# A change to a kernel

A Trainium2 kernel in raw Bass. Each change is traced through the code before it is run; then its result is given, and at the end why.

## The inputs

From the reference program:

~~~python
kernel_name = 'mk_xattn_ffn_d4_seqx_r8_e48c22'
~~~

The reference program's inputs, by name, type and shape:

~~~text
x: float32 [128, 64, 128]
ctx_1024: float32 [128, 64, 128]
mask_Bx1xSxS2_ff0: float32 [128, 1, 64, 64]
mask_SxS2_bk1: bool [64, 64]
L0_xattn_w_q: float32 [128, 128]
L0_xattn_w_k: float32 [128, 128]
L0_xattn_w_v: float32 [128, 128]
L0_xattn_w_o: float32 [128, 128]
L0_ffn_W: float32 [128, 128]
L0_ffn_Wp: float32 [32, 128]
L0_ffn_bp: float32 [32]
L0_ffn_sim: float32 [32, 4]
L0_ffn_temp: float32 [1]
L0_ffn_Wd0: float32 [1, 128]
L0_ffn_Wu0: float32 [128, 1]
L0_ffn_Wd1: float32 [2, 128]
L0_ffn_Wu1: float32 [128, 2]
L0_ffn_Wd2: float32 [4, 128]
L0_ffn_Wu2: float32 [128, 4]
L0_ffn_Wd3: float32 [8, 128]
L0_ffn_Wu3: float32 [128, 8]
L1_xattn_Wq: float32 [128, 128]
L1_xattn_Wk: float32 [128, 128]
L1_xattn_Wv: float32 [128, 128]
L1_xattn_bv: float32 [128]
L1_xattn_Wo: float32 [128, 128]
L1_xattn_bo: float32 [128]
L1_ffn_gate_w: float32 [16, 128]
L1_ffn_w1: float32 [16, 128, 64]
L1_ffn_w3: float32 [16, 128, 64]
L1_ffn_w2: float32 [16, 64, 128]
L2_xattn_wo_w: float32 [128, 128]
L2_xattn_wo_b: float32 [128]
L2_ffn_W_r: float32 [128, 128]
L2_ffn_W_k: float32 [128, 128]
L2_ffn_W_v: float32 [128, 128]
L2_ffn_mu_r: float32 [128]
L2_ffn_mu_k: float32 [128]
L3_xattn_Wq: float32 [128, 128]
L3_xattn_bq: float32 [128]
L3_xattn_Wk: float32 [128, 128]
L3_xattn_bk: float32 [128]
L3_xattn_Wv: float32 [128, 128]
L3_xattn_bv: float32 [128]
L3_xattn_Wo: float32 [128, 128]
L3_xattn_bo: float32 [128]
L3_ffn_wqkv: float32 [2, 128, 1536]
L3_ffn_q_scale: float32 [2, 64]
L3_ffn_k_scale: float32 [2, 64]
L3_ffn_wo: float32 [2, 512, 128]
L3_ffn_ln_g: float32 [2, 128]
L3_ffn_ln_b: float32 [2, 128]
L3_ffn_w1: float32 [2, 128, 682]
L3_ffn_b1: float32 [2, 682]
L3_ffn_w2: float32 [2, 341, 128]
L3_ffn_b2: float32 [2, 128]
~~~

## The kernel

This version passes the check below. Parts that the changes do not touch are left out, as marked.

~~~python
from contextlib import ExitStack
import numpy as np
import concourse.bass as bass
from concourse import mybir
F32 = mybir.dt.float32
ACT = mybir.ActivationFunctionType
ALU = mybir.AluOpType
AX = mybir.AxisListType.X
P = 128
S = 64
NSEQ = 128
TILES = NSEQ * S // P
GT = 4
GROUPS = TILES // GT
GTOK = GT * P
GSEQ = GTOK // S
HEADS = 16
HD = P // HEADS
PAIRS = HEADS // 2
RG = 2
RH = HEADS // RG
RP = P // RG
VC = HD + 1
# ... lines 24 to 31 left out
LHEADS, LD, LPAIRS = 8, 64, 4
INNER = LHEADS * LD
HALF = LD // 2
DEPTH = 2
HID = 341
HC = [(c * P, min(P, HID - c * P)) for c in range((HID + P - 1) // P)]
GROUP_SIGNALS = """
gated_v biased fetched qk_copied p_scaled bias_added a_in_psum added blended bn_done c_loaded chain damped exp_ready expo_ready g_in_psum gated
gates_in_psum gates_ready gates_t_ready gelu_done hidden_in_psum k_in_psum k_placed
kt_ready l_newton l_root l_squared ln_ready logit_ready lv_in_psum m_loaded max_ready
mixed newton norm_ready norms o_ready ot_in_psum ot_ready picked products pt_ready pt_low
q_in_psum qk_in_psum qk_turned qt_ready r0_ready rec_ready relu_done r_in_psum root_steps rotated
route_in_psum router_copied scored shift_loaded shifted sig silu_done squared summed carried
sums_ready times_up top_ready turned unit v_copied v_done v_even v_in_psum v_odd var_ready
weighted x_norm_ready xt_in_psum xt_ready y_done y_ready""".split()
NEG = -(2.0 ** 100)
class Signal:
    def __init__(self, sem):
        self.sem, self.base, self.per, self.ahead = sem, 0, 0, 0
    def opens(self, per, ahead=0):
        self.per, self.ahead = per, ahead
    def closes(self, groups):
        self.base += self.per * groups + self.ahead
        self.per = self.ahead = 0
    def at(self, g, k):
        return g * self.per + (self.base + k)
def build_program(nc, w, x_in, ctx_t, mask_l2, mask_l3, out):
    with ExitStack() as ctx:
        def sb(name, shape, dt=F32):
            return ctx.enter_context(nc.sbuf_tensor(name, shape, dt))
        signals = {}
        def signal(name, per=0, ahead=0):
            if name not in signals:
                assert per == 0 or name in GROUP_SIGNALS, name
                signals[name] = Signal(ctx.enter_context(nc.semaphore(name)))
            signals[name].opens(per, ahead)
            return signals[name]
        def close_stage(groups=GROUPS):
# ... lines 70 to 77 left out
        attn_w = {n: sb("w_" + n, [P, P]) for n in (
            "L0_q", "L0_k", "L0_v", "L0_o", "L1_q", "L1_k", "L1_v", "L1_o", "L2_o",
            "L3_q", "L3_k", "L3_v", "L3_o")}
        row_bias = {n: sb("b_" + n, [P, P]) for n in ("L1_o", "L2_o", "L3_o")}
        col_bias = {n: sb("b_" + n, [P, 1]) for n in ("L1_v", "L3_v", "L3_q", "L3_k")}
# ... lines 83 to 87 left out
        kblk = [sb(f"kblk{i}", [P, RH, GTOK]) for i in range(2)]
# ... lines 89 to 93 left out
        x_norm_t = sb("x_norm_t", [P, GTOK])
# ... lines 95 to 110 left out
        wide = [t[:, :, :].rearrange("p a b -> p (a b)")[:, i * GTOK:(i + 1) * GTOK]
# ... lines 112 to 150 left out
        ps_s = ctx.enter_context(nc.psum_tensor("ps_s", [P, 4, 512], F32))
        ps_scores = [ps_s[:, 2 * i:2 * i + 2, :] for i in range(2)]
        ps_pt = ctx.enter_context(nc.psum_tensor("ps_pt", [P, 2, 512], F32))
        ps_o = ctx.enter_context(nc.psum_tensor("ps_o", [P, 512], F32))
        ps_pj = ctx.enter_context(nc.psum_tensor("ps_pj", [P, 512], F32))
        carried = signal("carried", GT)
        loaded = signal("loaded")
        loaded_late = signal("loaded_late")
        zeroed = signal("zeroed")
        marked = signal("marked")
        drawn = signal("drawn")
        blanked = [signal("blanked0"), signal("blanked1")]
        picks_32 = probs[0][:, :, :].rearrange("p h k -> p (h k)")
# ... lines 164 to 170 stand in the diff
        late_loads += [(w_low[n][:, :], w["low_" + n]) for n in ("W", "Wp", "sim", "bp", "temp")]
        late_loads += [(w_route[:, 0:PROJ], w["low_WpT"]), (w_route[:, PROJ + NLR:ROUTE], w["low_Wd"]),
                       (w_up[0:RSUM, :], w["low_Wu"]), (w_gate[:, :], w["moe_gate"]), (w_1[:, :, :], w["moe_1"]),
                       (w_3[:, :, :], w["moe_3"]), (w_2[:, :, :], w["moe_2"])]
        late_loads += [(w_mix[n][:, :], w["mix_" + n]) for n in "rkv"]
        late_loads += [(mu[n][:, :], w["mu_" + n]) for n in "rk"]
        late_loads += [(rot_base[:, :, :], w["rot"]), (rot_scale[:, :, :, :], w["rot_scale"])]
        for l in range(DEPTH):
            late_loads += [(w_qkv[l][:, :], w["wqkv"][l]), (w_lo[l][:, :, :], w["lo"][l]),
# ... lines 180 to 182 left out
        def zero_keys_and_values(eng, i):
            blank = blanked[i]
            eng.memset(v2[i][:, :, :, :, :], 0.0).then_inc(blank.sem, 1)
            for j in range(2):
                eng.wait_ge(blank.sem, 1 + j)
# ... lines 188 to 204 stand in the diff
                    dve.memset(row_bias[n][:, :], 0.0).then_inc(zeroed.sem, 1)
                dve.memset(ones[:, :], 1.0).then_inc(zeroed.sem, 1)
                dve.memset(minus_half[:, :], -0.5).then_inc(marked.sem, 1)
                dve.memset(w_up[:, :], 0.0).then_inc(zeroed.sem, 1)
                dve.memset(gates[:, :, :], 0.0).then_inc(zeroed.sem, 1)
                zero_keys_and_values(dve, 0)
                for part_, s in zip(x_chunks, x_loaded):
                    dve.wait_ge(s.sem, 16)
                    for t in range(part_.start, part_.stop):
                        dve.bn_stats(stats_all[:, t, :], x[:, t, :]).then_inc(carried.sem, 1)
                dve.wait_ge(loaded.sem, 16 * len(loads))
                dve.tensor_scalar(masks["L3"][:, :], mask_l3_in[:, :], -NEG, NEG, ALU.mult, ALU.add)\
                   .then_inc(marked.sem, 1)
                dve.wait_ge(drawn.sem, 14)
                for to, of in ((ident_16, ident), (masks["L1"], mask_l1_sb), (masks["causal"], causal)):
                    dve.tensor_copy(to[:, :], of[:, :]).then_inc(marked.sem, 1)
                dve.tensor_copy(pick_expert[:, :, :].rearrange("p c i -> p (c i)"), picks_32).then_inc(marked.sem, 1)
            @block.gpsimd
            def _(pool):
                zero_keys_and_values(pool, 1)
                pool.wait_ge(blanked[1].sem, 4)
# ... lines 226 to 229 left out
                pool.affine_select(out=ident[:, :], in_=ident[:, :], compare_op=ALU.not_equal, fill=1.0,
                                   base=0, pattern=[[-1, P]], channel_multiplier=1).then_inc(drawn.sem, 1)
                pool.wait_ge(drawn.sem, 2)
                pool.memset(mask_l1_sb[:, :], 0.0).then_inc(drawn.sem, 1)
                for b in range(2):
                    rows = mask_l1_sb[b * S:(b + 1) * S, :]
                    pool.wait_ge(drawn.sem, 3 + 2 * b)
                    pool.affine_select(out=rows, in_=rows, compare_op=ALU.is_gt, fill=NEG,
                                       base=0, pattern=[[-1, S]], channel_multiplier=1)\
# ... lines 239 to 243 left out
                for b in range(2):
                    rows = causal[b * S:(b + 1) * S, :]
                    pool.wait_ge(drawn.sem, 8 + b)
                    pool.affine_select(out=rows, in_=rows, compare_op=ALU.is_ge, fill=NEG,
                                       base=0, pattern=[[-1, S]], channel_multiplier=1)\
# ... lines 249 to 253 left out
                for k in range(3):
                    pool.affine_select(out=picks, in_=picks, compare_op=ALU.not_equal, fill=1.0, base=-EXPERTS * k,
                                       pattern=[[-2, EC], [-1, 2], [0, INTER]], channel_multiplier=1)\
# ... lines 257 to 262 stand in the diff
        pe_turn = signal("pe_turn")
        bn_done = signal("bn_done")
        var_ready = signal("var_ready")
# ... lines 266 to 270 left out
        xt_ready = signal("xt_ready")
        added = signal("added")
        chain_all = signal("chain_all")
        roots_all = signal("roots_all")
        def open_front(added_per, norm=True, root_on_pool=False, carry=False):
            for s, per in ((xt_in_psum, 1), (xt_ready, 1), (added, added_per)):
# ... lines 277 to 289 left out
        def tile_stats(dve, g, u, shifted=None):
            rows = tile_of(g, u) if shifted is None else shifted[:, u, :]
            dve.bn_stats(bn[:, u, :], rows).then_inc(bn_done.sem, 1)
# ... lines 293 to 296 left out
        def variance(dve, g):
            dve.wait_ge(bn_done.sem, bn_done.at(g, GT))
            dve.tensor_tensor(mean[:, :], bn[:, :, 1], bn[:, :, 4], ALU.add).then_inc(bn_done.sem, 1)
            dve.tensor_tensor(mean_gap[:, :], bn[:, :, 1], bn[:, :, 4], ALU.subtract)\
               .then_inc(bn_done.sem, 1)
            dve.tensor_tensor(dev[:, :], bn[:, :, 2], bn[:, :, 5], ALU.add).then_inc(bn_done.sem, 1)
            dve.wait_ge(bn_done.sem, bn_done.at(g, GT + 3))
            dve.tensor_scalar(mean[:, :], mean[:, :], 0.5, None, ALU.mult).then_inc(bn_done.sem, 1)
# ... lines 305 to 371 left out
        def root_act(act, g):
# ... lines 373 to 376 left out
            act.activation(r0[:, :], var_log[:, :], ACT.Exp, scale=-0.5).then_inc(r0_ready.sem, 1)
# ... lines 378 to 401 left out
        def has(g):
            return not isinstance(g, int) or 0 <= g < GROUPS
        def wait_past(eng, s, g, k):
# ... lines 405 to 411 stand in the diff
            masked = mask_per_seq is not None
            open_front(GT, norm=False, carry=True)
            c_loaded = signal("c_loaded", 16)
            m_loaded = signal("m_loaded", 64 if masked else 0)
            k_placed = signal("k_placed", 16 * HEADS)
            k_in_psum = signal("k_in_psum", 1 if project else 0)
            kt_ready = signal("kt_ready", 1 if project else 0)
# ... lines 419 to 421 left out
            q_in_psum = signal("q_in_psum", 1 if project else 0)
            qt_ready = signal("qt_ready", 1 if project else 0)
# ... lines 424 to 426 left out
            exp_ready = signal("exp_ready", GT)
# ... lines 428 to 435 left out
            bias_added = signal("bias_added", 1 if bv is not None else 0)
            bias_made = signal("bias_made_" + name)
            q_signal = qt_ready if project else xt_ready
# ... lines 439 to 444 stand in the diff
                @block.sync
                def _(sp):
                    def load(g, par):
                        wait_past(sp, v_in_psum, g - 1, 0)
                        sp.sem_inc(sp_turn.sem, 1)
                        wait_past(sp, c_loaded, g, 0)
                        sp.sem_inc(sp_turn.sem, 1)
                        src = ctx_t[:, bass.ds(g * GTOK, GTOK)].rearrange("p (b k) -> p b k", k=S)
                        sp.dma_start(ci[par][:, :, 0, :], src).then_inc(c_loaded.sem, 16)
                        if masked:
                            wait_past(sp, scored, g - 1, 0)
                            sp.sem_inc(sp_turn.sem, 1)
                            wait_past(sp, m_loaded, g, 0)
                            sp.sem_inc(sp_turn.sem, 1)
                            for c in range(RG):
                                for b in range(2):
                                    sp.dma_start(mask2[par][c * S:(c + 1) * S, :, b, :],
                                                 mask_per_seq[b * S:(b + 1) * S, bass.ds(g * GT, GT), :])\
                                      .then_inc(m_loaded.sem, 16)
                    def place_keys(g, par):
                        if project:
                            sp.wait_ge(kt_ready.sem, kt_ready.at(g, 1))
                            sp.sem_inc(sp_turn.sem, 1)
                        else:
                            sp.wait_ge(c_loaded.sem, c_loaded.at(g, 16))
                            sp.sem_inc(sp_turn.sem, 1)
                            wait_past(sp, k_placed, g, 0)
                            sp.sem_inc(sp_turn.sem, 1)
                        wait_past(sp, scored, g - 1, 0)
                        sp.sem_inc(sp_turn.sem, 1)
                        src = k_t[:, :] if project else ci[par][:, :, 0, :]
                        for h in range(HEADS):
                            rows = slice(h * HD, (h + 1) * HD)
                            dst = kblk[par][rows, h % RH, :]
                            if not project:
                                dst = dst.rearrange("p (b k) -> p b k", k=S)
                            sp.dma_start(dst, src[rows]).then_inc(k_placed.sem, 16)
                    def body(g, par):
                        if has(g + 2):
                            if not project:
# ... lines 485 to 494 stand in the diff
                        pool.wait_ge(x_norm_ready.sem, x_norm_ready.at(g, GT))
                        pool.sem_inc(pool_turn.sem, 1)
                        rows = x[:, bass.ds(g * GT, GT), :]
                        pool.tensor_tensor(rows, rows, out_bias[name][:, :].unsqueeze(1).broadcast_to([P, GT, P]),
                                           ALU.add).then_inc(bias_added.sem, 1)
                    pool.wait_ge(bias_made.sem, 3)
                    run_pipeline(pool, body, 0)
                @block.vector
                def _(dve):
                    def values_even(g, par):
                        dve.wait_ge(v_in_psum.sem, v_in_psum.at(g, 1))
                        wait_past(dve, summed, g - 1, 0)
                        src = ps_pj[0:S, :].rearrange("p (b r d) -> p b r d", b=GSEQ, d=HD)
                        dve.tensor_copy(v2[par][0:S, :, :, 0, 0:HD], src).then_inc(v_even.sem, 1)
# ... lines 509 to 517 left out
                    def divide(g, u):
# ... lines 519 to 522 left out
                        dve.reciprocal(inverse, accumulated[:, :, HD]).then_inc(rec_ready.sem, 1)
# ... lines 524 to 527 left out
                    def add_residual(g, u):
                        if u == 0 and bv is not None:
                            dve.wait_ge(bias_added.sem, bias_added.at(g, 1))
# ... lines 531 to 533 left out
                        if relu:
                            dve.scalar_tensor_tensor(out=rows, in0=projected, scalar=0.0, in1=rows, op0=ALU.max,
                                                     op1=ALU.add).then_inc(added.sem, 1)
# ... lines 537 to 587 left out
                    if bv is not None:
                        dve.tensor_copy(o[:, :, :].rearrange("p h d -> p (h d)"), bv[:, 0:1].broadcast_to([P, P]))\
                           .then_inc(bias_made.sem, 1)
                    run_pipeline(dve, body, 2)
                @block.scalar
# ... lines 593 to 599 stand in the diff
                        if bk is None:
                            act.activation(k_t[:, :], ps_pj[:, :], ACT.Copy).then_inc(kt_ready.sem, 1)
                        else:
                            act.activation(k_t[:, :], ps_pj[:, :], ACT.Identity, bias=bk[:, 0:1])\
                               .then_inc(kt_ready.sem, 1)
                    def values_odd(g, par):
                        act.wait_ge(v_in_psum.sem, v_in_psum.at(g, 1))
                        wait_past(act, summed, g - 1, 0)
                        src = ps_pj[S:P, :].rearrange("p (b r d) -> p b r d", b=GSEQ, d=HD)
                        act.activation(v2[par][S:P, :, :, 1, 0:HD], src, ACT.Copy).then_inc(v_odd.sem, 1)
                    def x_transposed(g, par):
                        act.wait_ge(xt_in_psum.sem, xt_in_psum.at(g, 1))
                        if project:
                            wait_past(act, q_in_psum, g, 0)
                            act.activation(x_norm_t[:, :], ps_pj[:, :], ACT.Copy).then_inc(xt_ready.sem, 1)
                        else:
                            wait_past(act, scored, g - 1, 0)
                            act.activation(q_t[par][:, :], ps_pj[:, :], ACT.Copy).then_inc(xt_ready.sem, 1)
                    def queries(g, par):
# ... lines 619 to 622 left out
                        if bq is None:
                            act.activation(q_t[par][:, :], ps_pj[:, :], ACT.Copy).then_inc(qt_ready.sem, 1)
# ... lines 625 to 627 left out
                    def exponentials(g, u):
                        act.wait_ge(shifted.sem, shifted.at(g, u + 1))
                        p = probs[u % 2][:, :, :]
                        act.activation(p, p, ACT.Exp, scale=scale).then_inc(exp_ready.sem, 1)
                    def copy_turned(g, u):
                        act.wait_ge(turned.sem, turned.at(g, u + 1))
                        wait_past(act, summed, g, u)
                        act.activation(probs_t[:, :, :], ps_pt[:, :, :].rearrange("p a (r t) -> p (a r) t", t=P),
                                       ACT.Copy).then_inc(pt_ready.sem, 1)
                    def o_transposed(g, u):
                        act.wait_ge(ot_in_psum.sem, ot_in_psum.at(g, u + 1))
                        wait_past(act, y_ready, g, u)
                        act.activation(o_t[:, :], ps_pt[:, 0, 0:P], ACT.Copy).then_inc(ot_ready.sem, 1)
# ... lines 641 to 671 left out
                    if bv is not None:
                        act.wait_ge(bias_made.sem, 2)
                        act.activation(out_bias[name][:, :], projected, ACT.Copy).then_inc(bias_made.sem, 1)
                    run_pipeline(act, body, 2)
# ... lines 676 to 681 stand in the diff
                            pe.wait_ge(c_loaded.sem, c_loaded.at(g, 16))
                            pe.matmul(ps_pj[:, :], wk[:, :], ci[par][:, :, 0, :], start=True, stop=True)\
                              .then_inc(k_in_psum.sem, 1)
                    def turn_x(g):
                        if project:
                            pe.wait_ge(kt_ready.sem, kt_ready.at(g, 1))
                        transpose_x(pe, g)
                    def project_q(g):
                        if not project:
                            return
                        pe.wait_ge(xt_ready.sem, xt_ready.at(g, 1))
                        pe.matmul(ps_pj[:, :], wq[:, :], x_norm_t[:, :], start=True, stop=True)\
                          .then_inc(q_in_psum.sem, 1)
                    def project_v(g, par):
                        pe.wait_ge(c_loaded.sem, c_loaded.at(g, 16))
# ... lines 697 to 702 left out
                    def scores(g, u, par):
                        if u == 0:
                            pe.wait_ge(q_signal.sem, q_signal.at(g, 1))
                            pe.wait_ge(k_placed.sem, k_placed.at(g, 16 * HEADS))
# ... lines 707 to 710 left out
                        bank = ps_scores[u % 2]
                        plain = mask is None and not masked
                        for c in range(0 if plain else RG):
                            rows = slice(c * RP, (c + 1) * RP)
                            for b in range(2):
                                dst = bank[b * S:(b + 1) * S, c, :]
# ... lines 717 to 825 left out
        class Steps:
            def __init__(self, eng, sig, g, k=0):
                self.eng, self.sig, self.g, self.k = eng, sig, g, k
# ... lines 829 to 837 left out
        def prepare_low_rank():
# ... lines 839 to 843 left out
            with nc.Block() as block:
                @block.vector
                def _(dve):
                    step = Steps(dve, prep, 0)
                    step(dve.tensor_tensor(sq[0:PROJ, :], sim[:, :], sim[:, :], ALU.mult))
                    step(dve.tensor_scalar(temp[:, :], temp[:, :], float(np.log(100.0)), None, ALU.min))
                    step(dve.memset(wide[0][:, 0:P], 0.0))
                    step(dve.tensor_scalar(wide[0][0:PROJ, 0:P], ones[0:PROJ, :], w_low["bp"][:, 0:1], None, ALU.mult))
                    dve.wait_ge(prep_pe.sem, 1)
                    step(dve.tensor_scalar(nrm, ps_pj[:, 0:NLR], 1e-24, float(2 ** LOG_SCALE), ALU.max, ALU.mult))
                    dve.wait_ge(prep_act.sem, 3)
                    step(dve.tensor_tensor(work, root_, root_, ALU.mult))
                    step(dve.tensor_tensor(work, work, nrm, ALU.mult))
                    step(dve.tensor_scalar(work, work, -0.5, 1.5, ALU.mult, ALU.add))
                    step(dve.tensor_tensor(root_, root_, work, ALU.mult))
                    step(dve.tensor_scalar(root_, root_, float(2 ** LOG_SCALE), None, ALU.mult))
                    step(dve.tensor_scalar(root_, root_, temp[:, 0:1], None, ALU.mult))
                    step(dve.tensor_tensor(sim[:, :], sim[:, :], root_[0:PROJ, :], ALU.mult))
                    dve.wait_ge(prep_pe.sem, 3)
                    step(dve.tensor_copy(w_route[:, PROJ:PROJ + NLR], ps_pj[:, 0:NLR]))
                    step(dve.tensor_copy(b_route[:, 0:PROJ + NLR], ps_o[:, 0:PROJ + NLR]))
                    step(dve.memset(b_route[:, PROJ + NLR:ROUTE], 0.0))
                @block.scalar
                def _(act):
                    act.preload_act_table_set(LN_EXP)
                    act.wait_ge(prep.sem, prep.at(0, 2))
                    act.activation(temp[:, :], temp[:, :], ACT.Exp).then_inc(prep_act.sem, 1)
                    act.wait_ge(prep.sem, prep.at(0, 5))
                    act.activation(work, nrm, ACT.Ln).then_inc(prep_act.sem, 1)
                    act.wait_ge(prep_act.sem, 2)
                    act.activation(root_, work, ACT.Exp, scale=-0.5).then_inc(prep_act.sem, 1)
                @block.tensor
                def _(pe):
                    pe.wait_ge(prep.sem, prep.at(0, 4))
                    pe.matmul(ps_pj[:, 0:NLR], ones[0:PROJ, :], sq[0:PROJ, :], start=True, stop=True)\
                      .then_inc(prep_pe.sem, 1)
                    pe.wait_ge(prep.sem, prep.at(0, 12))
                    pe.matmul(ps_pj[:, 0:NLR], w_low["Wp"][:, :], sim[:, :], start=True, stop=True)\
                      .then_inc(prep_pe.sem, 1)
                    pe.matmul(ps_o[:, 0:PROJ], wide[0][0:PROJ, 0:P], ident[0:PROJ, 0:PROJ], start=True, stop=True)
                    pe.matmul(ps_o[:, PROJ:PROJ + NLR], wide[0][0:PROJ, 0:P], sim[:, :], start=True, stop=True)\
                      .then_inc(prep_pe.sem, 1)
        def low_rank_experts():
            open_front(1, norm=False, carry=True)
            route_in_psum = signal("route_in_psum", 1)
            chain = signal("chain", 25)
            norm_ready = signal("norm_ready", 1)
            root_steps = signal("root_steps", 2)
            logit_ready = signal("logit_ready", 1)
            expo_ready = signal("expo_ready", 1)
            gates_ready = signal("gates_ready", NLR)
# ... lines 895 to 901 stand in the diff
                        if not first:
                            pe.wait_ge(xt_ready.sem, xt_ready.at(g - 1, 1))
                        transpose_x(pe, g)
                        pe.wait_ge(xt_ready.sem, xt_ready.at(g, 1))
                        if not first:
                            pe.wait_ge(chain.sem, chain.at(g - 1, 1))
# ... lines 908 to 912 left out
                    def base(g, par):
                        pe.wait_ge(added.sem, added.at(g, 0))
# ... lines 915 to 917 left out
                    def up(g):
# ... lines 919 to 924 left out
                        for u in range(GT):
                            last = pe.matmul(ps_o[:, u * P:(u + 1) * P], gates_t[:, u * P:(u + 1) * P],
                                             w_up[:, :], start=False, stop=True, skip_group_check=True)
                        last.then_inc(y_done.sem, 1)
                    def body(g, par, ahead, ahead2):
                        base(g, par)
# ... lines 931 to 936 stand in the diff
                @block.scalar
                def _(act):
                    act.preload_act_table_set(LN_EXP)
                    def route_exps(g):
# ... lines 941 to 943 left out
                        act.activation(tiny["c"][:, :], tiny["b"][:, :], ACT.Exp, scale=-0.5)\
                           .then_inc(root_steps.sem, 1)
                        act.wait_ge(logit_ready.sem, logit_ready.at(g, 1))
                        act.activation(small["b"][:, :, 0:NLR], small["a"][:, :, 0:NLR], ACT.Exp)\
                           .then_inc(expo_ready.sem, 1)
                    def body(g, par, ahead, ahead2):
                        act.wait_ge(gates_in_psum.sem, gates_in_psum.at(g, 1))
                        act.wait_ge(y_done.sem, y_done.at(g, 0))
                        act.activation(gates_t[:, :], ps_pt[:, 1, :], ACT.Copy).then_inc(gates_t_ready.sem, 1)
                        if ahead:
                            route_exps(g + 1)
# ... lines 955 to 960 stand in the diff
                    run_groups_2(act, body)
                @block.vector
                def _(dve):
                    def col(t, i):
                        return small[t][:, :, i]
                    def choose(g, more):
                        step = Steps(dve, chain, g)
# ... lines 968 to 972 left out
                        sq = wide[1][:, 0:GT * PROJ].rearrange("p (u c) -> p u c", u=GT)
# ... lines 974 to 1000 left out
                        dve.wait_ge(expo_ready.sem, expo_ready.at(g, 1))
# ... lines 1002 to 1014 left out
                        while step.k < 25:
                            step.k += 1
                            dve.sem_inc(chain.sem, 1)
                    def body(g, par, ahead, ahead2):
# ... lines 1019 to 1022 left out
                        dve.tensor_tensor(flat, ps_o[:, :], flat, ALU.add).then_inc(added.sem, 1)
# ... lines 1024 to 1030 left out
        def mixture():
            open_front(1, norm=False, carry=True)
            CH = 20
# ... lines 1034 to 1036 left out
            chain = signal("chain", CH)
# ... lines 1038 to 1040 left out
            expo_ready = signal("expo_ready", 1)
# ... lines 1042 to 1047 left out
            weighted = signal("weighted", EC, 2)
            mixed = signal("mixed", EC, SLOTS)
            bank_g = [ps_scores[i][:, 0, :] for i in range(2)]
# ... lines 1051 to 1057 stand in the diff
                    def router(g, par):
                        pe.wait_ge(xt_ready.sem, xt_ready.at(g, 1))
                        for u in range(GT):
                            last = pe.matmul(ps_pj[:, u * EXPERTS:(u + 1) * EXPERTS],
                                             q_t[par][:, u * P:(u + 1) * P], w_gate[:, :], start=True, stop=True)
                        last.then_inc(router_in_psum.sem, 1)
                    def transpose_gates(g):
                        pe.wait_ge(gates_ready.sem, gates_ready.at(g, 3))
                        for u in range(GT):
                            last = pe.transpose(ps_pj[:, u * P:(u + 1) * P], gates[:, u, :], ident[:, :])
# ... lines 1068 to 1081 left out
                    def mix(g, c):
                        pe.wait_ge(weighted.sem, weighted.at(g, c + 3))
                        if c == 0:
                            pe.wait_ge(added.sem, added.at(g, 0))
# ... lines 1086 to 1111 left out
                def _(act):
# ... lines 1113 to 1143 left out
                def _(dve):
# ... lines 1145 to 1163 left out
                    def choose(g):
                        step = Steps(dve, chain, g, 3)
                        src, at = "e", 1
                        for dst in ("f", "g", "f", "g"):
# ... lines 1168 to 1170 left out
                            src, at = dst, 2 * at
# ... lines 1172 to 1205 left out
                    def body(g, par, ahead, ahead2):
# ... lines 1207 to 1221 left out
                        dve.tensor_tensor(flat, ps_o[:, :], flat, ALU.add).then_inc(added.sem, 1)
# ... lines 1223 to 1231 left out
                        combine(0, c)
                    run_groups_2(dve, body)
            close_stage()
        def channel_mix():
            open_front(1, norm=False, carry=True)
            k_in_psum = signal("k_in_psum", 1)
            r_in_psum = signal("r_in_psum", 1)
            relu_done = signal("relu_done", 1)
            squared = signal("squared", 1)
            v_done = signal("v_done", 1)
            sig = signal("sig", 1)
            gated_v = signal("gated_v", 1)
# ... lines 1244 to 1246 left out
            bank_v = ps_o[:, :]
            k_act, gate = wide[0:2], wide[2:4]
            w_now = {"k": wide[4][:, 0:P], "r": wide[4][:, P:2 * P]}
# ... lines 1250 to 1256 stand in the diff
                        pe.wait_ge(xt_ready.sem, xt_ready.at(g, 1))
                        wait_past(pe, relu_done, g - 1, 0)
# ... lines 1259 to 1261 left out
                        pe.matmul(out_k, w_past["k"], past, start=False, stop=True).then_inc(k_in_psum.sem, 1)
                    def gates_in(g, par):
# ... lines 1264 to 1266 left out
                        for b in range(GSEQ):
                            dst = bank_r[par][(b % 2) * S:(b % 2 + 1) * S, b // 2 * P:(b // 2 + 1) * P]
                            pe.matmul(dst, padded[par][:, b, 1:S + 1], w_now["r"], start=True, stop=False)
                            last = pe.matmul(dst, padded[par][:, b, 0:S], w_past["r"], start=False, stop=True)
                        last.then_inc(r_in_psum.sem, 1)
                    def values(g, par):
                        pe.wait_ge(squared.sem, squared.at(g, 1))
                        wait_past(pe, gated_v, g, 0)
# ... lines 1275 to 1281 left out
                    def body(g, par):
                        if has(g):
                            values(g, par)
                        if has(g + 2):
                            turn(g + 2)
                        if has(g + 1):
# ... lines 1288 to 1298 stand in the diff
                        wait_past(act, r_in_psum, g - 1, 0)
                        act.activation(padded[par][:, :, 1:S + 1],
                                       ps_pj[:, :].rearrange("p (b t) -> p b t", t=S), ACT.Copy)\
                           .then_inc(xt_ready.sem, 1)
                    def clamp(g, par):
                        act.wait_ge(k_in_psum.sem, k_in_psum.at(g, 1))
                        wait_past(act, v_done, g - 1, 0)
                        act.activation(k_act[par], bank_k[par], ACT.Relu).then_inc(relu_done.sem, 1)
                    def gates_of(g, par):
                        act.wait_ge(r_in_psum.sem, r_in_psum.at(g, 1))
                        wait_past(act, added, g - 1, 0)
# ... lines 1310 to 1320 left out
                def _(pool):
                    def square(g, par):
                        pool.wait_ge(relu_done.sem, relu_done.at(g, 1))
                        pool.sem_inc(pool_turn.sem, 1)
                        pool.tensor_tensor(k_act[par], k_act[par], k_act[par], ALU.mult).then_inc(squared.sem, 1)
                    run_pipeline(pool, square, 0)
                @block.vector
                def _(dve):
                    def body(g, par):
                        if has(g + 2):
                            norm_window(dve, g + 2)
                        if has(g):
                            dve.wait_ge(v_done.sem, v_done.at(g, 1))
                            dve.wait_ge(sig.sem, sig.at(g, 1))
                            dve.tensor_tensor(gate[par], gate[par], bank_v, ALU.mult).then_inc(gated_v.sem, 1)
                            dve.wait_ge(gated_v.sem, gated_v.at(g, 1))
                            flat = window_of(g)
                            dve.tensor_tensor(flat, gate[par], flat, ALU.add).then_inc(added.sem, 1)
# ... lines 1339 to 1355 left out
        def move_shifted(sp, last=False):
            half = P // 2
            def load(g, par):
                rows = bass.ds(g * GT, GT)
                sp.dma_start(hi[par][:, :, 0:half], x[:, rows, 0:half]).then_inc(shift_loaded.sem, 16)
                for b in range(2):
                    sp.dma_start(hi[par][b * S + 1:(b + 1) * S, :, half:P],
                                 x[b * S:(b + 1) * S - 1, rows, half:P]).then_inc(shift_loaded.sem, 16)
# ... lines 1364 to 1384 left out
        biased = signal("biased")
        fetched = signal("fetched")
        first_rows = signal("first_rows")
        tables = signal("tables")
        def prepare_layers():
            with nc.Block() as block:
                @block.gpsimd
                def _(pool):
                    for i in range(2):
                        for b in range(2):
                            pool.memset(hi[i][b * S:b * S + 1, :, P // 2:P], 0.0).then_inc(first_rows.sem, 1)
                @block.vector
                def _(dve):
                    for l in range(DEPTH):
                        for a in range(2):
                            sc = rot_scale[:, l, a, :]
                            dve.tensor_tensor(rot[l][:, 2 * a, :], rot_base[:, 2 * a, :], sc, ALU.mult)\
                               .then_inc(tables.sem, 1)
                            for lo, hi_ in ((0, HALF), (HALF, 0)):
                                dve.tensor_tensor(rot[l][:, 2 * a + 1, lo:lo + HALF],
                                                  rot_base[:, 2 * a + 1, lo:lo + HALF],
                                                  sc[:, hi_:hi_ + HALF], ALU.mult).then_inc(tables.sem, 1)
        parked = [t[:, :].rearrange("p (u c) -> p u c", u=GT) for t in (k_t, x_norm_t)]
        def normalise_residual():
# ... lines 1409 to 1415 left out
            with nc.Block() as block:
                @block.sync
                def _(sp):
                    sp.dma_start(out, x[:, :, :]).then_inc(in_out.sem, 16)
                    sp.wait_ge(in_out.sem, 16)
                @block.scalar
                def _(act):
                    act.preload_act_table_set(LN_EXP)
                    act.wait_ge(all_chain.sem, 7)
                    act.activation(log_, dev_, ACT.Ln).then_inc(all_root.sem, 1)
                    act.wait_ge(all_root.sem, 1)
                    act.activation(root_, log_, ACT.Exp, scale=-0.5).then_inc(all_root.sem, 1)
                @block.gpsimd
                def _(pool):
                    tiles = x[:, back, :]
                    shape = [P, back.stop - back.start, P]
                    pool.wait_ge(in_out.sem, 16)
                    pool.wait_ge(all_chain.sem, 4)
                    pool.tensor_tensor(tiles, tiles, mean_[:, back].unsqueeze(2).broadcast_to(shape), ALU.subtract)\
                        .then_inc(centred.sem, 1)
                    pool.wait_ge(centred.sem, 1)
                    pool.wait_ge(all_chain.sem, 11)
                    pool.tensor_tensor(tiles, tiles, root_[:, back].unsqueeze(2).broadcast_to(shape), ALU.mult)\
                        .then_inc(centred.sem, 1)
                @block.vector
                def _(dve):
# ... lines 1442 to 1465 left out
        def local_attention(l):
# ... lines 1467 to 1478 left out
            qk_copied = signal("qk_copied", GT)
# ... lines 1480 to 1483 left out
            exp_ready = signal("exp_ready", GT)
            sums_ready = signal("sums_ready", GT)
            rec_ready = signal("rec_ready", GT)
            p_scaled = signal("p_scaled", GT)
# ... lines 1488 to 1505 left out
            with nc.Block() as block:
                @block.sync
                def _(sp):
                    move_shifted(sp)
                @block.tensor
                def _(pe):
# ... lines 1512 to 1615 left out
                def _(act):
# ... lines 1617 to 1673 left out
                def _(pool):
# ... lines 1675 to 1705 left out
                def _(dve):
# ... lines 1707 to 1773 left out
        def gated_mlp(l):
            NC = len(HC)
# ... lines 1776 to 1780 left out
            g_in_psum = signal("g_in_psum", NC)
            a_in_psum = signal("a_in_psum", NC)
            gelu_done = signal("gelu_done", NC)
            gated = signal("gated", NC)
# ... lines 1785 to 1787 left out
            with nc.Block() as block:
                @block.sync
                def _(sp):
                    move_shifted(sp, last)
                @block.tensor
                def _(pe):
# ... lines 1794 to 1814 left out
                def _(act):
                    act.preload_act_table_set("gelu_and_others")
                    def copy_normed(g, par, wait_use):
                        act.wait_ge(xt_in_psum.sem, xt_in_psum.at(g, 1))
                        if wait_use:
                            act.wait_ge(a_in_psum.sem, a_in_psum.at(g - 1, 0))
                        act.activation(q_t[par][:, :], ps_pj[:, :], ACT.Identity, scale=ln_gb[l][:, 0:1],
                                       bias=ln_gb[l][:, 1:2]).then_inc(xt_ready.sem, 1)
                    def body(g, par, ahead):
                        for c, (at, m) in enumerate(HC):
                            act.wait_ge(g_in_psum.sem, g_in_psum.at(g, c + 1))
                            act.wait_ge(y_done.sem, y_done.at(g, 0))
                            act.activation(wide[3 + c][0:m, :], bank_g[c % 2][0:m, :], ACT.Gelu,
                                           bias=b_up1[l][0:m, NC + c:NC + c + 1]).then_inc(gelu_done.sem, 1)
                        if ahead:
                            copy_normed(g + 1, 1 - par, True)
                    copy_normed(0, 0, False)
                    run_groups(act, body)
                @block.gpsimd
                def _(pool):
# ... lines 1835 to 1863 left out
                def _(dve):
                    def gate(g, c):
                        m = HC[c][1]
                        dve.wait_ge(a_in_psum.sem, a_in_psum.at(g, c + 1))
                        dve.wait_ge(gelu_done.sem, gelu_done.at(g, c + 1))
                        dve.wait_ge(y_done.sem, y_done.at(g, 0))
                        dve.scalar_tensor_tensor(out=wide[c][0:m, :], in0=bank_a[c % 2][0:m, :],
                                                 scalar=b_up1[l][0:m, c:c + 1], in1=wide[3 + c][0:m, :],
                                                 op0=ALU.add, op1=ALU.mult).then_inc(gated.sem, 1)
                    def body(g, par):
# ... lines 1874 to 1887 left out
                        if now:
                            dve.wait_ge(y_done.sem, y_done.at(g, 1))
                            dve.wait_ge(biased.sem, biased.at(g, biased.per))
                            flat = window_of(g)
                            dve.tensor_tensor(flat, ps_o[:, :], flat, ALU.add).then_inc(added.sem, 1)
# ... lines 1893 to 1898 left out
        flat_parts = kblk[1][:, :, :].rearrange("p h t -> p (h t)")
        rotated_qk, crossed_qk = ([flat_parts[:, (2 * m + i) * 2 * INNER:(2 * m + i + 1) * 2 * INNER] for i in range(2)]
                                  for m in range(2))
        mu_ready = signal("mu_ready")
        def wait_for_late_loads():
            with nc.Block() as block:
# ... lines 1905 to 1911 stand in the diff
        cross_attention("L1", 1.0 / np.sqrt(HD), mask=masks["L1"])
        mixture()
        cross_attention("L2", 1.0, mask_per_seq=mask_l2, project=False, relu=True)
        channel_mix()
        cross_attention("L3", 1.0 / np.sqrt(HD), mask=masks["L3"])
# ... lines 1917 to 1921 left out
def rotary_tables():
    half = np.arange(0, LD, 2, dtype=np.float32)
    t = np.arange(S, dtype=np.float32)
    freqs = t[:, None] * (np.float32(1) / np.float32(10000) ** (half / np.float32(LD)))[None, :]
    freqs = np.concatenate([freqs, freqs], axis=1)
    base = (half + np.float32(0.4 * LD)) / np.float32(1.4 * LD)
    scale = base[None, :] ** ((t - S // 2) / np.float32(S // 2))[:, None]
    scale = np.concatenate([scale, scale], axis=1)
# ... lines 1930 to 1993 left out
~~~

## The check

Each version is built for the chip and then run in the instruction-level simulator with its race detector on. The run must end, and the outputs must be finite and agree with the reference within bounds. A version can fail by a data race, a semaphore race, a deadlock, NaN or inf, wrong values, a read of memory that it has not written, or a refusal by the build. The simulator fills memory that was never written with NaN and refuses most reads of bytes that still belong to an earlier tile.

## Change 1, to the kernel above

~~~diff
--- before.py
+++ after.py
@@ -164,7 +164,7 @@
         x_chunks = [slice(i * TILES // 4, (i + 1) * TILES // 4) for i in range(4)]
         x_loaded = [signal(f"x_loaded{i}") for i in range(4)]
         loads = [(mask_l3_in[0:S, :], mask_l3), (mask_l3_in[S:P, :], mask_l3)]
-        loads += [(attn_w[n][:, :], w[n]) for n in attn_w if n.startswith("L0")]
+        loads += [(attn_w[n][:, :], w[n]) for n in attn_w if n.startswith("L0") and n != "L0_k"]
         late_loads = [(attn_w[n][:, :], w[n]) for n in attn_w if not n.startswith("L0")]
         late_loads += [(row_bias[n][0:1, :], w["b" + n]) for n in row_bias]
         late_loads += [(col_bias[n][:, :], w["b" + n]) for n in col_bias]
@@ -188,17 +188,73 @@
                 eng.memset(v2[i][j * S:(j + 1) * S, :, :, j, HD:VC], 1.0).then_inc(blank.sem, 1)
             eng.wait_ge(blank.sem, 3)
             eng.memset(kblk[i][:, :, :], 0.0).then_inc(blank.sem, 1)
+        class KeysAhead:
+            def __init__(self, name, groups=2, project=True):
+                self.name, self.groups, self.projects = name, groups, project
+                self.room = [wide[5], x_norm_t[:, :]][0:groups]
+                self.bank = [ps_pj[:, :], ps_o[:, :]][0:groups]
+                self.read = signal("ctx_ahead_" + name)
+                self.in_psum, self.copied = signal("k_in_psum"), signal("kt_ready")
+                self.placed = signal("k_placed")
+            def load(self, sp):
+                for i, room in enumerate(self.room):
+                    sp.dma_start(room, ctx_t[:, i * GTOK:(i + 1) * GTOK]).then_inc(self.read.sem, 16)
+            def project(self, pe):
+                if not self.projects:
+                    return
+                pe.wait_ge(self.read.sem, 16 * self.groups)
+                for room, bank in zip(self.room, self.bank):
+                    pe.matmul(bank, attn_w[self.name + "_k"][:, :], room, start=True, stop=True)\
+                      .then_inc(self.in_psum.sem, 1)
+            def copy(self, act):
+                if not self.projects:
+                    return
+                bias = col_bias.get(self.name + "_k")
+                for i, (room, bank) in enumerate(zip(self.room, self.bank)):
+                    act.wait_ge(self.in_psum.sem, self.in_psum.base + i + 1)
+                    if bias is None:
+                        act.activation(room, bank, ACT.Copy).then_inc(self.copied.sem, 1)
+                    else:
+                        act.activation(room, bank, ACT.Identity, bias=bias[:, 0:1]).then_inc(self.copied.sem, 1)
+            def banks_free(self, pe):
+                if self.projects:
+                    pe.wait_ge(self.copied.sem, self.copied.base + self.groups)
+            def place(self, sp):
+                if not self.projects:
+                    sp.wait_ge(self.read.sem, 16 * self.groups)
+                for i, room in enumerate(self.room):
+                    if self.projects:
+                        sp.wait_ge(self.copied.sem, self.copied.base + i + 1)
+                    if i:
+                        sp.wait_ge(self.placed.sem, self.placed.base + 16 * HEADS)
+                    for h in range(HEADS):
+                        rows = slice(h * HD, (h + 1) * HD)
+                        sp.dma_start(kblk[i][rows, h % RH, :], room[rows]).then_inc(self.placed.sem, 16)
+                sp.wait_ge(self.placed.sem, self.placed.base + 16 * HEADS * self.groups)
+            def run(self, sp):
+                self.load(sp)
+                self.place(sp)
+        key_weight = signal("key_weight")
+        keys_ahead = KeysAhead("L0", 1)
         with nc.Block() as block:
             @block.sync
             def _(sp):
+                sp.dma_start(attn_w["L0_k"][:, :], w["L0_k"]).then_inc(key_weight.sem, 16)
+                keys_ahead.load(sp)
                 for part_, s in zip(x_chunks, x_loaded):
                     sp.dma_start(x[:, part_, :], x_in[:, part_, :]).then_inc(s.sem, 16)
                 for dst, src in loads:
                     sp.dma_start(dst, src).then_inc(loaded.sem, 16)
-                sp.wait_ge(zeroed.sem, len(row_bias) + 3)
-                for dst, src in late_loads:
-                    sp.dma_start(dst, src).then_inc(loaded_late.sem, 16)
+                sp.wait_ge(blanked[0].sem, 4)
+                keys_ahead.place(sp)
                 sp.wait_ge(loaded.sem, 16 * len(loads))
+            @block.tensor
+            def _(pe):
+                pe.wait_ge(key_weight.sem, 16)
+                keys_ahead.project(pe)
+            @block.scalar
+            def _(act):
+                keys_ahead.copy(act)
             @block.vector
             def _(dve):
                 for n in row_bias:
@@ -257,6 +313,7 @@
                         .then_inc(drawn.sem, 1)
                     pool.wait_ge(drawn.sem, 12 + k)
         carried.closes(GROUPS)
+        loaded.base = 16 * len(loads)
         sp_turn = signal("sp_turn")
         pool_turn = signal("pool_turn")
         dve_turn = signal("dve_turn")
@@ -405,7 +462,7 @@
             value = s.at(g, k)
             if not isinstance(value, int) or value > s.base:
                 eng.wait_ge(s.sem, value)
-        def cross_attention(name, scale, mask=None, mask_per_seq=None, project=True, relu=False):
+        def cross_attention(name, scale, mask=None, mask_per_seq=None, project=True, relu=False, ahead=2):
             wq, wk, wv, wo = (attn_w.get(f"{name}_{n}", ident) for n in "qkvo")
             bv, bo = col_bias.get(name + "_v"), row_bias.get(name + "_o")
             bq, bk = col_bias.get(name + "_q"), col_bias.get(name + "_k")
@@ -439,6 +496,8 @@
             accumulated = ps_o[:, 0:HEADS * VC].rearrange("p (h c) -> p h c", c=VC)
             projected = ps_o[:, 384:384 + P]
             value_weights = wv[:, :].rearrange("p (r j d) -> p r j d", j=2, d=HD)
+            def in_advance(g):
+                return isinstance(g, int) and g < ahead
             def scores_of(u):
                 return ps_scores[u % 2].rearrange("p c (h k) -> p (c h) k", k=S)
             with nc.Block() as block:
@@ -485,10 +544,14 @@
                                 wait_past(sp, k_placed, g + 1, 0)
                                 sp.sem_inc(sp_turn.sem, 1)
                             load(g + 2, par)
-                            place_keys(g + 2, par)
+                            if not in_advance(g + 2):
+                                place_keys(g + 2, par)
                     run_pipeline(sp, body, 2)
                 @block.gpsimd
                 def _(pool):
+                    if name == "L0":
+                        for dst, src in late_loads:
+                            pool.dma_start(dst, src).then_inc(loaded_late.sem, 16)
                     if bv is None:
                         return
                     def body(g, par):
@@ -593,7 +656,7 @@
                 def _(act):
                     act.preload_act_table_set(LN_EXP)
                     def keys(g):
-                        if not project:
+                        if not project or in_advance(g):
                             return
                         act.wait_ge(k_in_psum.sem, k_in_psum.at(g, 1))
                         wait_past(act, k_placed, g, 0)
@@ -676,6 +739,8 @@
                 @block.tensor
                 def _(pe):
                     def project_k(g, par):
+                        if in_advance(g):
+                            return
                         wait_past(pe, v_even, g, 0)
                         wait_past(pe, v_odd, g, 0)
                         if project:
@@ -895,7 +960,11 @@
             gates_in_psum = signal("gates_in_psum", 1)
             gates_t_ready = signal("gates_t_ready", 1)
             y_done = signal("y_done", 1)
+            keys_ahead = KeysAhead("L1")
             with nc.Block() as block:
+                @block.sync
+                def _(sp):
+                    keys_ahead.run(sp)
                 @block.tensor
                 def _(pe):
                     def turn_and_route(g, par, first=False):
@@ -931,6 +1000,8 @@
                         up(g)
                         if ahead2:
                             turn_and_route(g + 2, par)
+                    keys_ahead.project(pe)
+                    keys_ahead.banks_free(pe)
                     turn_and_route(0, 0, True)
                     turn_and_route(1, 1)
                     run_groups_2(pe, body)
@@ -955,6 +1026,7 @@
                         if ahead2:
                             copy_x_transposed(act, g + 2, par, y_done, y_done.at(g, 1))
                     all_roots(act)
+                    keys_ahead.copy(act)
                     copy_x_transposed(act, 0, 0, None, 0)
                     copy_x_transposed(act, 1, 1, None, 0)
                     route_exps(0)
@@ -1051,7 +1123,11 @@
             bank_u = [ps_scores[i][:, 1, :] for i in range(2)]
             bank_s = [ps_pt[:, i, :] for i in range(2)]
             hid = wide[0:SLOTS]
+            keys_ahead = KeysAhead("L2", project=False)
             with nc.Block() as block:
+                @block.sync
+                def _(sp):
+                    keys_ahead.run(sp)
                 @block.tensor
                 def _(pe):
                     pe.sem_inc(mixed.sem, SLOTS)
@@ -1250,7 +1326,11 @@
             w_past = {"k": wide[4][:, 2 * P:3 * P], "r": wide[4][:, 3 * P:4 * P]}
             padded = [t[:, :, :, :].rearrange("p b j k -> p (b j k)")[:, 0:GSEQ * (S + 1)]
                       .rearrange("p (b t) -> p b t", t=S + 1) for t in ci]
+            keys_ahead = KeysAhead("L3")
             with nc.Block() as block:
+                @block.sync
+                def _(sp):
+                    keys_ahead.run(sp)
                 @block.tensor
                 def _(pe):
                     def keys(g, par):
@@ -1288,11 +1368,14 @@
                             gates_in(g + 1, 1 - par)
                         if has(g + 2):
                             keys(g + 2, par)
+                    keys_ahead.project(pe)
+                    keys_ahead.banks_free(pe)
                     pe.wait_ge(mix_ready.sem, 8)
                     run_pipeline(pe, body, 2)
                 @block.scalar
                 def _(act):
                     all_roots(act)
+                    keys_ahead.copy(act)
                     act.preload_act_table_set("sigmoid_and_others")
                     def place(g, par):
                         act.wait_ge(xt_in_psum.sem, xt_in_psum.at(g, 1))
@@ -1905,7 +1988,7 @@
                 @block.sync
                 def _(sp):
                     sp.wait_ge(loaded_late.sem, 16 * len(late_loads))
-        cross_attention("L0", 1.0 / np.sqrt(HD))
+        cross_attention("L0", 1.0 / np.sqrt(HD), ahead=1)
         wait_for_late_loads()
         prepare_low_rank()
         low_rank_experts()
~~~

### Trace

1. The hunks, in order.
- Loads: `L0_k` leaves `loads`.
- `KeysAhead` is new. It uses `wide[5]`, `x_norm_t`, `ps_pj`, `ps_o`, `kblk`, and the semaphores `k_in_psum`, `kt_ready`, `k_placed`, `ctx_ahead_*`.
- The first block gains `key_weight`, PE and ACT bodies; the late loads and the `zeroed` wait leave it.
- `loaded.base` is set.
- `cross_attention` gains `ahead` and `in_advance`; `place_keys`, `keys` and `project_k` skip groups in advance. The late loads go to the Pool queue in L0.
- `low_rank_experts`, `mixture` and `channel_mix` each construct a `KeysAhead`, with SP, PE and ACT additions (`mixture` SP only).
- L0 is called with `ahead=1`.

2. First block, counts. The constructor calls `signal("k_in_psum")`, `signal("kt_ready")`, `signal("k_placed")`, each with per 0. PE waits `key_weight` 16 and `ctx_ahead_L0` 16, then one matmul adds 1 to `k_in_psum`. ACT waits for its base + 1, copies `ps_pj` over `wide[5]`, and adds 1 to `kt_ready`. SP waits `blanked[0]` 4 (v2 memset, two ones memsets, kblk memset) and `kt_ready` at its base + 1, then issues 16 DMAs: they add 256 to `k_placed`, waited in full. The matmul read of `wide[5]` ends before the copy overwrites it, because the copy waits on the matmul's own increment. The block's counts agree. What `wide[5]` aliases is in left-out lines; that remains unread.

3. L0 with `ahead=1`. GROUPS = 64 / 4 = 16. `signal("k_placed", 256)` keeps the base, so `at(0, 256)` = base + 256, met by the early placement. For g = 1, `k_in_psum.at(1, 1)` = base + 2: above the base, one early and one from `project_k(1)`. For g = 15 it is base + 16. The early increments replace those of group 0, so the closing base, 16 higher, matches the real count.

4. Late loads. Does removing `sp.wait_ge(zeroed.sem, len(row_bias) + 3)` let a DMA into `row_bias[n][0:1]` or `w_up` overtake the DVE memset? The memsets are in the first block and the DMAs now start in a later block, L0's. The end of the earlier block separates them in the structure this kernel uses throughout. `wait_for_late_loads` still waits for `16 * len(late_loads)` after L0. The L0 body uses `attn_w` L0 names, which are in `loads` or `key_weight`; the latter was waited by PE in the first block. The Pool return on `bv is None` comes after the DMA issues. Closed.

5. L1's early keys in `low_rank_experts`. The constructor opens the three key signals with per 0. None of the printed signals opened by that function is one of them (`route_in_psum`, `chain`, `norm_ready`, and so on). PE adds 2 to `k_in_psum`, ACT adds 2 to `kt_ready`, SP adds 512 to `k_placed`. `banks_free` holds PE until `kt_ready` base + 2 before `ps_pj` and `ps_o` are used again. L1 then opens with per 1 and 256 from an unchanged base, and groups 0 and 1 are already counted. The counts agree.

6. L1 with `ahead=2`: what did the skipped waits protect? `project_k(1)` used to run `wait_past(pe, v_even, 1, 0)` and the same for `v_odd`, that is, until group 0's values had left `ps_pj`. It now returns first. `turn_x(1)` itself waits `kt_ready.at(1, 1)`, met before the block began, and then calls `transpose_x`, which writes a bank. If PE issues `project_v(0, ...)` before `turn_x(1)`, DVE and ACT may still be reading `ps_pj` when the transpose writes it. The PE body's order and `transpose_x` are left out, so this stays a possible race.

7. `mixture`, L2. `project=False` makes `project` and `copy` empty. The read semaphore is waited to 32 before the 32 placing DMAs. The key signals are not among the printed names of `mixture`. With `hid = wide[0:SLOTS]`, whether `wide[5]` is shared depends on `SLOTS`, which is not printed.

8. `channel_mix`, L3. Does any name of the stage coincide with the key signals here? The stage opens with:
`k_in_psum = signal("k_in_psum", 1)`
and the diff later adds `keys_ahead = KeysAhead("L3")`, whose constructor runs `self.in_psum, self.copied = signal("k_in_psum"), signal("kt_ready")`. `signal` returns the one stored object after `signals[name].opens(per, ahead)`, with defaults 0 and 0. So the stage's own `k_in_psum` has its `per` changed from 1 to 0 before any body is built.

9. Values with B for the base. `at(g, k)` is `g * self.per + (self.base + k)`, so `k_in_psum.at(g, 1)` = B + 1 for g = 0, 7 and 15 alike. Before the pipeline, `keys_ahead.project(pe)` issues two matmuls, each adding 1: the semaphore is B + 2. The stage's own matmul, `pe.matmul(out_k, w_past["k"], past, ...).then_inc(k_in_psum.sem, 1)`, first raises it to B + 3.

10. The consumer is `clamp(g, par)`: `act.wait_ge(k_in_psum.sem, k_in_psum.at(g, 1))`, B + 1, then `wait_past(act, v_done, g - 1, 0)`, then `act.activation(k_act[par], bank_k[par], ACT.Relu)`. At g = 0 the first wait is met by the early key matmul. The second asks for nothing from this stage's PE work on `bank_k[0]`. Could ACT's program order supply the missing edge? `place` earlier on ACT waits `xt_in_psum` and writes `padded`; it raises `xt_ready`, which PE awaits before `out_k`. That orders the place before the matmul, and nothing orders the matmul before `clamp`. At g = 7, `v_done` of an earlier group does not cover group 7's key matmul either.

11. The kind of failure. `clamp` may read `bank_k[par]` while PE writes it: an unordered PSUM read against a write. The Trainium skill's PSUM page says the chip does not arbitrate an engine reading the bank and quadrant TensorE is writing, and raises a collision. The increments of `k_in_psum` come from PE in its matmul order, so the fault is missing ordering over the data, not mixed increments. Wrong values would follow, but the race detector meets the unordered pair.

12. Afterwards `closes` adds 0 × 16 to the base while the semaphore stands at B + 18, so L3's waits such as `at(2, 1)` would be slack too. That comes later than step 10.

13. Forecast. The lost `per` and the early increments in `channel_mix` hold on every schedule, and leave `clamp` unordered with the matmul it reads. The possible race of step 6, in L1, would come earlier and is of the same kind. No printed line makes a cyclic wait or an illegal operand. A data race is expected first.

Verdict before the run: it fails with a data race (chance of passing: 3 in 100).

### Result

The version failed with a data race.

~~~text
PsumBankConflict: PSUM bank conflict (core 0): PE WRITE(ps_s) and the earlier Activation READ(ps_s) both use PSUM bank 0, partitions 0-31, and nothing orders them: the earlier instruction is Activation instruction #1012 and engine PE is only synchronized with Activation instructions through #1011.
Prior Instruction I-11045 : ACT Activation wait:S[k_in_psum]>=34 out=[dt.float32@probs0_set:[[1024, 128], [1, 512]]] in=[dt.float32@ps_s_set:[[2048, 128], [1, 512]], 0, 1, 0] func=ActivationFunctionType.Relu  update:S[relu_done]++1
Current Instruction I-10805 :  PE Matmult wait:S[xt_ready]>=82 out=[dt.float32@ps_s_set:[[2048, 128], [1, 512]]] in=[dt.float32@ci0_set+1:[[1024, 128], [65, 8], [1, 64]], dt.float32@probs_t_set:[[1024, 128], [1, 128]]] start_tensor_calc=True stop_tensor_calc=False tile_size=(128, 128) tile_position=(0, 0) 
~~~

## Trying a fix

Steps 8 to 10 found this. Activation #1012 is `clamp`, passing `k_in_psum` >= 34 on increments of the early key matmuls; PE, synchronized only through #1011, then writes bank 0 after `xt_ready` >= 82. A repair must count `out_k` apart from them: restoring `per` alone would not.

~~~diff
--- before.py
+++ after.py
@@ -1311,5 +1311,5 @@
         def channel_mix():
             open_front(1, norm=False, carry=True)
-            k_in_psum = signal("k_in_psum", 1)
+            k_in_psum = signal("q_in_psum", 1)
             r_in_psum = signal("r_in_psum", 1)
             relu_done = signal("relu_done", 1)
~~~

`out_k` and `clamp` now share `q_in_psum`, which the early keys never raise and whose step stays 1, so each clamp waits for its own matmul. It closes at 16 increments; `k_in_psum` enters L3 with its base plus the two early counts, as in L1. The risks are a left-out use of `q_in_psum` in this stage, or aliasing of the early buffers in `channel_mix` that the first race hid. Both look unlikely. Chance of passing: 86 in 100.

The patched version passed the check.

The run confirms that moving `out_k` and `clamp` to `q_in_psum` cures the fault. Nothing of the change is given up, and no printed line shows another place to mend. The patched version was not run on a chip. "A repair must count `out_k` apart from them" is too strong: with `per` at 1, waits raised by the two early counts would order it too. That no left-out line of the stage uses `q_in_psum` was a guess.

## Why change 1 failed

A wait for at least a count orders its engine behind an event only if its value is above every count that the semaphore can reach without that event. `at` gives such a value only if `per`, the base and `k` together account for all increments that can come before the event. Before the change, `k_in_psum` in `channel_mix` kept the `per` of 1 and was raised only by the stage's own matmul, which kept `clamp` behind it. The recount from printed lines gives a base of 32, so a wait of 33 where 34 is printed; `close_stage` and the pipeline helpers are left out, and the difference stays open.

A chip would be harmed too (not run): a read ahead of the matmul takes old data even where the two accesses do not collide.

The trace in hindsight. The forecast was right, and by the real cause. Step 9 decided it with the early increments, which meet the wait at g = 0 whatever `per` is; step 8 added the reset of `per`, which tells in later groups, and step 10 the missing edge to `clamp`.

The B + 18 of step 12 recounts as 2 + 16. The patched version lacks that drift, since `k_in_psum` gets only the two early increments there.

Step 6 rested on the left-out PE order and `transpose_x`. The patched version keeps those lines and passes, so the detector finds no such race; that settles nothing about a chip. Steps 2 and 7 left the aliasing of `wide[5]` and `SLOTS` open; the passing run likewise reports nothing there.

To carry over. When a helper that fetches signals by name is added to a stage, compare its names with those the stage has opened: here a second `signal(...)` call reset `per`, and the helper's increments satisfied the stage's own wait.
